# A change to a kernel

A Trainium2 kernel in raw Bass. Each change is traced through the code before it is run; then its result is given, and at the end why.

## The inputs

From the reference program:

~~~python
kernel_name = 'mk_cond_resid_d2_seqx_r4_969e3c'
~~~

The reference program's inputs, by name, type and shape:

~~~text
x: float32 [2, 1024, 256]
fside_Bx8_0: float32 [2, 8]
condB_sharedgateprob: float32 [2]
itok_B_0_2: int32 [2]
L0_cond_Wg: float32 [8, 256, 1024]
L0_cond_Wu: float32 [8, 256, 1024]
L0_cond_Wd: float32 [8, 1024, 256]
L0_cond_Sg: float32 [256, 1024]
L0_cond_Su: float32 [256, 1024]
L0_cond_Sd: float32 [1024, 256]
L1_cond_W1: float32 [256, 64]
L1_cond_b1: float32 [64]
L1_cond_v: float32 [64]
~~~

## The kernel

This version passes the check below. Parts that the changes do not touch are left out, as marked.

~~~python
import itertools
from contextlib import ExitStack
from math import prod
import concourse.bass as bass
from concourse import mybir
F32 = mybir.dt.float32
F32R = mybir.dt.float32r
I32 = mybir.dt.int32
ALU = mybir.AluOpType
ACT = mybir.ActivationFunctionType
AX_X = mybir.AxisListType.X
P = 128
# ... lines 13 to 17 left out
def cond_resid_kernel(nc, x, fside, shared_gate, prompt_type, Wg, Wu, Wd, Sg, Su, Sd, W1, b1, v, out):
    B, S, D = x.shape
# ... lines 20 to 26 left out
    PAIR = 2
# ... lines 28 to 44 left out
    NG = len(groups)
# ... lines 46 to 53 left out
    with ExitStack() as ctx:
# ... lines 55 to 137 left out
        before = sb("before", [P, P])
        after = sb("after", [P, P])
# ... lines 140 to 231 left out
        xT_copied = sem("xT_copied")
# ... lines 233 to 236 left out
        xs_split = [sem(f"xs_split{b}") for b in range(B)]
# ... lines 238 to 378 left out
        FIRST_TURN, LAST_TURN = NU + 2, NG - 1
# ... lines 380 to 388 left out
        ROUNDED = ((1, 2, 0, 4, 5, 7, 6, 3), (1, 2, 7, 6, 4, 5, 3))
        COPIED = (1, 2, 4)
# ... lines 391 to 512 left out
        def _(pool):
# ... lines 514 to 589 left out
            def parts_lo():
                pool.wait_ge(gu0_hi_done, 3)
                nc.gpsimd.tensor_tensor(w0_parts[:, 1], raw[:, 0, 3:8, 0:P], w0_parts[:, 0].bitcast(F32),
                                        ALU.subtract).then_inc(gu0_split, 1)
# ... lines 594 to 617 left out
                for m, compare in ((blk_before, ALU.is_gt), (blk_after, ALU.is_lt), (blk_same, ALU.is_equal)):
                    const(nc.gpsimd.tensor_scalar(m[:], to[:], lane[:, 0:1], None, compare))
                const(nc.gpsimd.tensor_scalar(blk_pick[:], blk_same[:], first_lane[:, 0:1], None, ALU.mult))
            def blanks():
                for side in range(NT):
                    const(nc.gpsimd.memset(v_sb[(1 - side) * A:(2 - side) * A, side:side + 1], 0.0))
                const(nc.gpsimd.iota(pos_i[:], pattern=[[P, NJ]], base=0, channel_multiplier=1))
                const(nc.gpsimd.tensor_copy(pos[:], pos_i[:]))
            def flags():
                pool.wait_ge(l1_loaded, (2 + 2 * NT) * 16)
                const(nc.gpsimd.tensor_copy(ptype[:], ptype_i[:]))
                const(nc.gpsimd.tensor_scalar(is_pre[:], ptype[:], 0.0, None, ALU.is_equal))
                const(nc.gpsimd.tensor_scalar(is_post[:], ptype[:], 1.0, None, ALU.is_equal))
                const(nc.gpsimd.tensor_scalar(w_before[:], is_post[:], -1.0, 1.0, ALU.mult, ALU.add))
                const(nc.gpsimd.tensor_scalar(w_after[:], is_pre[:], -1.0, 1.0, ALU.mult, ALU.add))
                const(nc.gpsimd.tensor_tensor(w_self[:], is_pre[:], is_post[:], ALU.add))
            def biases():
                for flag, w in ((f_before, w_before), (f_after, w_after), (f_self, w_self)):
                    const(nc.gpsimd.tensor_scalar(flag[:], w[:], 1.0, -NEG_INF, ALU.subtract, ALU.mult))
                const(nc.gpsimd.tensor_tensor(cnt_slope[:], w_before[:], w_after[:], ALU.subtract))
                const(nc.gpsimd.tensor_scalar(cnt_rest[:], w_after[:], float(S - 1), None, ALU.mult))
                const(nc.gpsimd.tensor_tensor(cnt_rest[:], cnt_rest[:], w_self[:], ALU.add))
            def mask_of(b):
                one = slice(b, b + 1)
                const(nc.gpsimd.tensor_scalar(cnt[:, b, :], pos[:], cnt_slope[:, one], cnt_rest[:, one],
                                              ALU.mult, ALU.add))
                const(nc.gpsimd.tensor_scalar(mask[:, b, :], ident[:], w_self[:, one], None, ALU.mult))
                const(nc.gpsimd.tensor_scalar(mask_part[:], before[:], w_before[:, one], None, ALU.mult))
                const(nc.gpsimd.tensor_tensor(mask[:, b, :], mask[:, b, :], mask_part[:], ALU.add))
            def mask_after(b):
                const(nc.gpsimd.tensor_scalar(mask_part[:], after[:], w_after[:, b:b + 1], None, ALU.mult))
                const(nc.gpsimd.tensor_tensor(mask[:, b, :], mask[:, b, :], mask_part[:], ALU.add))
            def block_masks(b):
                one = slice(b, b + 1)
                for m, one_way, other_way in ((blk_mask, blk_before, blk_after), (blk_mask_to, blk_after, blk_before)):
                    const(nc.gpsimd.tensor_scalar(m[:, b, :], one_way[:], w_before[:, one], None, ALU.mult))
                    const(nc.gpsimd.tensor_scalar(blk_part[:], other_way[:], w_after[:, one], None, ALU.mult))
                    const(nc.gpsimd.tensor_tensor(m[:, b, :], m[:, b, :], blk_part[:], ALU.add))
            def mask_ends(b):
                for m in (mask[:, b, :], blk_mask[:, b, :], blk_mask_to[:, b, :]):
                    const(nc.gpsimd.tensor_scalar(m, m, 1.0, -NEG_INF, ALU.subtract, ALU.mult))
            def wide_mask():
                const(nc.gpsimd.tensor_copy(ident_r[:], ident[:]))
                const(nc.gpsimd.tensor_tensor(mask_wide[:], mask[:, 1, :].unsqueeze(1).broadcast_to([P, BANK // P, P]),
                                              zero[:, 0:1].unsqueeze(2).broadcast_to([P, BANK // P, P]), ALU.add))
            def make_gates():
                pool.wait_ge(gates_loaded, 2 * 16)
                nc.gpsimd.tensor_scalar(sg_rest[:], sg[:], -1.0, 1.0, ALU.mult, ALU.add).then_inc(gate_step, 1)
                nc.gpsimd.tensor_copy(gates[:, :, E:NEXP], sg[:].unsqueeze(2)).then_inc(gate_step, 1)
                pool.wait_ge(gate_step, 2)
                nc.gpsimd.tensor_tensor(gates[:, :, 0:E], probs[:], sg_rest[:].unsqueeze(2).broadcast_to([P, B, E]),
                                        ALU.mult).then_inc(gate_step, 1)
            split_first()
            combine_pair(0)
            combine_one(2)
            make_gates()
            parts_hi()
            combine_one(3)
            parts_lo()
            for n in range(NU):
                if n == PAIR:
                    combine_one(4)
                    combine_one(5)
                elif n % PAIR == 0 and n and n + PAIR < NU:
                    combine_pair(n // PAIR + 1)
                if n < PAIR:
                    split_d(n)
                k = n // PAIR - 1
                if n % PAIR == 0:
                    if k >= 1:
                        rest_d(k)
                    if k >= 1:
                        rest_td(k - 1)
                elif k >= 0:
                    sums_d(k)
            last = NU // PAIR - 1
            rest_d(last)
            rest_td(last - 1)
            sums_d(last)
            rest_td(last)
            def rest_carry(b, n):
                half = slice(n * BANK, (n + 1) * BANK)
                pool.wait_ge(carry_exp, b * NJ + (n + 1) * BANK // P)
                nc.gpsimd.tensor_tensor(carry_low[b][:], carry[b][:, half], low_carry[:, 0:1].broadcast_to([P, BANK]),
                                        ALU.mult).then_inc(carry_masked, 1)
                pool.wait_ge(carry_masked, b * NT + n + 1)
                pool.wait_ge(carry_rounded, b * NT + n + 1)
                nc.gpsimd.tensor_tensor(carry_r[b][:, half], carry_low[b][:], carry_r[b][:, half].bitcast(F32),
                                        ALU.add).then_inc(carry_done, 1)
            def sums_h(p):
                i = NU + p * PAIR
                pool.wait_ge(h_done[1], i + 1)
                pool.wait_ge(h_done[0], i + 1)
                if p:
                    pool.wait_ge(c_split["s2"], p)
                    pool.wait_ge(sum_made["s4"], p)
                nc.gpsimd.tensor_tensor(s3[:], a_own[:], a21[p % 2][:], ALU.subtract).then_inc(sum_made["s3"], 1)
                pool.wait_ge(sum_made["s3"], p + 1)
                pool.wait_ge(h_done[1], i + 2)
                nc.gpsimd.tensor_tensor(a21[p % 2][:], a21[p % 2][:], a_own[:], ALU.add).then_inc(sum_made["s1"], 1)
                pool.wait_ge(c_split["s3"], p + 1)
                nc.gpsimd.tensor_tensor(s3[:], a_own[:], s3[:], ALU.subtract).then_inc(sum_made["s2"], 1)
                pool.wait_ge(sum_made["s2"], p + 1)
                pool.wait_ge(h_done[0], i + 2)
                pool.wait_ge(c_split["a12"], p + 1)
                nc.gpsimd.tensor_tensor(a12[:], a12[:], s3[:], ALU.subtract).then_inc(sum_made["s4"], 1)
            def join():
                joins = [0]
                def joined_to(d, t, src):
                    dst = xT[:, 1, d, t * BANK:(t + 1) * BANK]
                    joins[0] += 1
                    nc.gpsimd.tensor_tensor(dst, dst, src, ALU.add).then_inc(joined, 1)
                    pool.wait_ge(joined, joins[0])
                pool.wait_ge(emptied, LAST_TURN - FIRST_TURN)
                joined_to(1, 0, xT[:, 1, 1, BANK:2 * BANK])
                pool.wait_ge(c_split["a12"], SPS + 1)
# ... lines 734 to 747 left out
            for b in range(B):
# ... lines 749 to 751 left out
                if b == 0:
                    for p in range(SPS):
# ... lines 754 to 781 left out
                        elif p in X1_SPLIT:
# ... lines 783 to 786 left out
                            k = X1_SPLIT.index(p)
# ... lines 788 to 790 left out
            pool.wait_ge(p_done[3], NG)
# ... lines 792 to 815 left out
        def _(act):
# ... lines 817 to 821 left out
            def copy_xT(b, *blocks):
                for t, k in blocks:
                    act.wait_ge(xT_done, (b * NT + t) * KD + k + 1)
                    nc.scalar.activation(xT[:, b, k, t * BANK:(t + 1) * BANK], acc[k][t][:],
                                         ACT.Copy).then_inc(xT_copied, 1)
            def round_x(b, q):
                if (b, q) == (1, ROUNDED[1][0]):
# ... lines 829 to 836 left out
            def round_w(n):
                act.wait_ge(t_step, sums_made(n))
                if n == 2:
                    act.wait_ge(p_done[3], 1)
                if n >= WR:
                    act.wait_ge(p_done[3], n - WR + 1)
                    act.wait_ge(wq_stored[n % WR], n // WR * 16)
                s, j = n // PAIR % RAWS, n % PAIR
                part = slice(2 if n == 1 else 0, NP)
                nc.scalar.activation(weights(n)[0][:, part, :], raw[:, s, 1 + part.start:8, j * P:(j + 1) * P],
                                     ACT.Copy).then_inc(gu_hi_done, 1)
# ... lines 848 to 858 left out
            def seed(i):
                act.wait_ge(p_done[1], i + 1)
                if i >= NU + 2:
                    act.wait_ge(h_done[0], i - 1)
                elif i >= 2:
                    act.wait_ge(h_split[0], i - 1)
                elif i == 1:
                    act.wait_ge(s_done[0], SQ[6] + 1)
                nc.scalar.activation(v_ps[i % 2][:], g_ps[:], ACT.Copy).then_inc(seeded, 1)
# ... lines 868 to 872 left out
            def keep_p7(i):
                act.wait_ge(p_done[7], i + 1)
                if i > 1:
                    act.wait_ge(up1_done, i - 1)
                nc.scalar.activation(p7_sb[:], e_ps[:], ACT.Copy).then_inc(p7_copied, 1)
            def keep_v(i):
                act.wait_ge(p_done[6], i + 1)
                if i > 1:
                    act.wait_ge(gate1_done, i - 1)
                nc.scalar.activation(v_part[:], v_ps[i % 2][:], ACT.Copy).then_inc(v_copied, 1)
            def gate_second(i):
                if i == 0:
                    act.wait_ge(p_done[4], 1)
                else:
                    act.wait_ge(gate1_done, i)
                    act.wait_ge(h_done[1], i)
                nc.scalar.activation(silu1[:], gate1[:] if i else e_ps[:], ACT.Silu).then_inc(silu1_done, 1)
            def round_h(t, i):
                act.wait_ge(h_done[t], i + 1)
                if i >= HB:
                    act.wait_ge(down_done[t], i - HB + 1)
                nc.scalar.activation(h_hi[t][:, i % HB, :], h_of(t, i), ACT.Copy).then_inc(h_hi_done[t], 1)
# ... lines 895 to 954 left out
            def exp_carry(b, blocks):
                act.wait_ge(dve_l1, DVE_L1["bias", b])
                for j in blocks:
                    n, at = j * P // BANK, slice(j * P % BANK, j * P % BANK + P)
                    src = carry[b][:, j * P:(j + 1) * P]
                    if b == 0:
                        act.wait_ge(max_copied, n + 1)
                    else:
                        act.wait_ge(max_done, b * NT + n + 1)
                        src = MAXB[b][n][:, at]
                    nc.scalar.activation(carry[b][:, j * P:(j + 1) * P], src, ACT.Exp,
                                         bias=carry_bias[:, b, j:j + 1]).then_inc(carry_exp, 1)
            def round_carry(b, n):
                half = slice(n * BANK, (n + 1) * BANK)
                act.wait_ge(carry_exp, b * NJ + (n + 1) * BANK // P)
                act.wait_ge(max_done, (b + 1) * NT)
                nc.scalar.activation(carry_r[b][:, half], carry[b][:, half], ACT.Copy,
                                     scale=carry_sign[:, 0:1]).then_inc(carry_rounded, 1)
            def exp_probs(b, blocks):
                act.wait_ge(col_ready, b + 1)
                for j in blocks:
                    n, at = j * P // BANK, slice(j * P % BANK, j * P % BANK + P)
                    src = probT[b][:, j, :]
                    if b == 0:
                        act.wait_ge(dve_l1, DVE_L1[f"parg{n}", b])
                    else:
                        act.wait_ge(mask_added, n + 1)
                        src = MAXB[b][n][:, at]
                    nc.scalar.activation(probT[b][:, j, :], src, ACT.Exp,
                                         bias=score_col[:, b, j:j + 1]).then_inc(prob_done, 1)
            def first_bank(k):
                if k == 0:
                    tanh(0, 0)
                elif k == 1:
                    copy_col(0)
                elif k in (6, 7):
                    copy_max(k - 6)
            def second_bank(k):
                if k == 1:
                    copy_row(0)
            round_x(0, 1)
            round_x(0, 2)
            act.wait_ge(xT_done, KD + 1)
            nc.scalar.activation(X21[0], acc[0][1][:], ACT.Copy).then_inc(xs_hi_done[0], 1)
            act.wait_ge(xs_split[0], 1)
            copy_xT(0, BLOCK[1])
            round_x(0, 4)
            act.wait_ge(staged_g[0], 16)
            nc.scalar.activation(weights(1)[0][:, 0:2, :], raw[:, 0, 1:3, P:PAIR * P], ACT.Copy).then_inc(gu1_hi_done, 1)
            act.wait_ge(xs_split[0], 2)
            copy_xT(0, BLOCK[2])
            gate_first(0)
            round_x(0, 5)
            act.wait_ge(xs_split[0], ROUNDED[0].index(4) + 1)
# ... lines 1009 to 1047 stand in the diff
                    round_td(0)
                if i % PAIR:
                    round_td(i // PAIR)
                else:
                    round_d(i // PAIR)
            def even(i, p):
                if p:
                    round_c("s1", p - 1)
                    round_c("s2", p - 1)
                seed(i + 1)
                gate_second(i)
                first_bank(L1_STEP.get(i))
                if p:
                    round_c("s4", p - 1)
                gate_first(i + 1)
                if p == SPS:
                    round_c("s3", p)
                keep_p7(i + 1)
                round_c("a11", p)
                keep_v(i + 1)
                second_bank(L1_STEP.get(i))
            def odd(i, p):
                if p < SPS:
                    round_c("s3", p)
                if i + 1 < NG:
                    seed(i + 1)
                if p == SPS:
                    act.wait_ge(c_used["a11"], SPS)
                    nc.scalar.activation(res[:], P_BANK["a11"], ACT.Copy).then_inc(p1_kept, 1)
                gate_second(i)
                if i + 1 < NG:
                    gate_first(i + 1)
                round_c("a22", p)
                if i + 1 < NG:
                    keep_p7(i + 1)
                round_c("a12", p)
                if i + 1 < NG:
                    keep_v(i + 1)
            for p in range(SPS + 1):
                even(NU + p * PAIR, p)
                odd(NU + p * PAIR + 1, p)
            halves = [range(n * BANK // P, (n + 1) * BANK // P) for n in range(NT)]
            exp_blocks(0)
            for n in range(NT):
                exp_carry(0, halves[n])
                round_carry(0, n)
                exp_probs(0, halves[n])
            act.wait_ge(c_used["s4"], SPS)
            act.wait_ge(prob_done, NJ)
            copy_sum(0)
            tanh(1, 0)
            tanh(1, 1)
            half = slice(NJ // 2, NJ)
            nc.scalar.activation(prob_hi[:, half, :], probT[0][:, half, :], ACT.Copy).then_inc(prob_hi_done, 1)
            copy_col(1)
# ... lines 1103 to 1109 left out
            exp_probs(1, halves[0])
            round_carry(1, 1)
            exp_probs(1, halves[1])
            b, blocks = SCALED[0], PARTS[SCALED[0]][SCALED[1]]
            act.wait_ge(dve_l1, DVE_L1[f"rden{blocks.start}", b])
            act.wait_ge(pool_done, b * NJ + blocks.stop)
            for i in blocks:
                nc.scalar.activation(x2[:, b, i, :], POOLED[i % len(POOLED)][:, 0:D], ACT.Copy,
                                     scale=rden[:, b, i:i + 1]).then_inc(scaled, 1)
        @block.vector
        def _(dve):
            nc.vector.memset(blank[:].bitcast(F32), 0.0).then_inc(blank_ready, 1)
            def half_of(b, t, k):
                return xT[:, b, k, t * BANK:(t + 1) * BANK]
            def combine_x(b, q):
                a11, a12, a21, a22 = (half_of(b, t, k) for t in range(NT) for k in range(KD))
                if b:
                    dve.wait_ge(xs_split[0], len(ROUNDED[0]))
                    dve.wait_ge(x_turned, KD * NT)
                dst = sum_of(b, q)
                if q == 5:
                    ins = nc.vector.scalar_tensor_tensor(out=dst, in0=a22 if b else acc[1][1][:], scalar=-1.0, in1=a21,
                                                         op0=ALU.mult, op1=ALU.subtract)
                elif q == 7:
                    ins = nc.vector.tensor_tensor(dst, a11, a21 if b else acc[0][1][:], ALU.subtract)
                elif q == 6:
                    dve.wait_ge(s_done[b], SQ[5] + 1)
                    ins = nc.vector.scalar_tensor_tensor(out=dst, in0=sum_of(b, 5), scalar=-1.0, in1=a11,
                                                         op0=ALU.mult, op1=ALU.subtract)
                else:
                    dve.wait_ge(s_done[b], SQ[6] + 1)
                    ins = nc.vector.tensor_tensor(dst, a12, sum_of(b, 6), ALU.subtract)
                ins.then_inc(s_done[b], 1)
            def turn_x(k, t):
                half = slice(t * BANK, (t + 1) * BANK)
                dve.wait_ge(x_cut_loaded[k], P // CUT * 16)
                nc.vector.transpose(xT[:, 1, k, half], x_cut[:, k, half]).then_inc(x_turned, 1)
            def rest_x(b, q):
                dve.wait_ge(xs_hi_done[b], ROUNDED[b].index(q) + 1)
                nc.vector.tensor_tensor(xs_lo[b][:, XQ[q], :], x_source(b, q),
                                        xs_hi[b][:, XQ[q], :].bitcast(F32), ALU.subtract).then_inc(xs_split[b], 1)
            def rest_w(n):
                dve.wait_ge(gu_hi_done, n)
                hi, lo = weights(n)
                s, j = n // PAIR % RAWS, n % PAIR
                part = slice(2 if n == 1 else 0, NP)
                nc.vector.tensor_tensor(lo[:, part, :], raw[:, s, 1 + part.start:8, j * P:(j + 1) * P],
                                        hi[:, part, :].bitcast(F32), ALU.subtract).then_inc(gu_split, 1)
            rest_x(0, 1)
            rest_x(0, 2)
            dve.wait_ge(xs_hi_done[0], ROUNDED[0].index(0) + 1)
            nc.vector.tensor_copy(half_of(0, 1, 0), acc[0][1][:]).then_inc(xT_own, 1)
            nc.vector.tensor_tensor(X21[1], acc[0][1][:], X21[0].bitcast(F32), ALU.subtract).then_inc(xs_split[0], 1)
            dve.wait_ge(xs_hi_done[0], ROUNDED[0].index(4) + 1)
# ... lines 1164 to 1175 stand in the diff
            rest_w(1)
            rest_x(0, 6)
            COMBINE_X1 = {X1_AT + 2 * k: (q,) for k, q in enumerate(SQ)}
            TURN_X1 = {X1_AT - 8 + 2 * k * NT + 2 * t: (k, t) for k in range(KD) for t in range(NT)}
            REST_X1 = {X1_AT + 9 + 2 * k: (q,) for k, q in enumerate(ROUNDED[1])}
            def gate_of(i):
                b, n = groups[i][:2]
                e = uses[n][0]
                return gates[:, b, e:e + 1]
            def second_gate(i):
                dve.wait_ge(p_done[4], i + 1)
                dve.wait_ge(v_copied, i)
                if i:
                    dve.wait_ge(silu1_done, i)
                nc.vector.tensor_tensor(gate1[:], e_ps[:], v_part[:], ALU.add).then_inc(gate1_done, 1)
# ... lines 1191 to 1197 stand in the diff
                dve.wait_ge(silu1_done, i + 1)
                if i:
                    dve.wait_ge(up1_done, i)
                else:
                    dve.wait_ge(p_done[3], 1)
                if i >= NU:
                    r, p = i - NU, (i - NU) // PAIR
                    if i == NU:
                        dve.wait_ge(gu_split, NU - 1)
                        dve.wait_ge(gu0_split, 3)
                        dve.wait_ge(d_split, NU)
                        dve.wait_ge(td_split, NU // PAIR)
                    if r % PAIR == 0:
                        dst = a21[p % 2]
                        if p >= 2:
                            dve.wait_ge(c_split["s1"], p - 1)
                    else:
                        dst = a_own
                        dve.wait_ge(c_split["a11"], p + 1)
                        if p < SPS:
                            dve.wait_ge(sum_made["s3"], p + 1)
                else:
                    dst = h1
                    if i:
                        dve.wait_ge(h_split[1], i)
                    else:
                        dve.wait_ge(gate_step, 3)
                nc.vector.scalar_tensor_tensor(out=dst[:], in0=silu1[:], scalar=gate_of(i), in1=up1[:] if i else UP0_BANK[:],
                                               op0=ALU.mult, op1=ALU.mult).then_inc(h_done[1], 1)
            def hidden_first(i):
                if i == 0:
                    dve.wait_ge(gate_step, 3)
                dve.wait_ge(silu0_done, i + 1)
                dve.wait_ge(p_done[3] if i else p_done[6], i + 1)
                if i < NU:
                    dst = v_ps[i % 2][:]
                else:
                    r, p = i - NU, (i - NU) // PAIR
                    if r % PAIR == 0:
                        dst = a_own[:]
                        if p:
                            dve.wait_ge(c_split["a22"], p)
                            dve.wait_ge(sum_made["s2"], p)
                    else:
                        dst = a12[:]
                        if p:
                            dve.wait_ge(c_split["s4"], p)
                nc.vector.scalar_tensor_tensor(out=dst, in0=silu0[:, i % 2, :], scalar=gate_of(i),
                                               in1=v_ps[i % 2][:], op0=ALU.mult, op1=ALU.mult).then_inc(h_done[0], 1)
            def rest_c(q, p):
                src = {"a11": a_own, "a22": a_own, "a12": a12, "s1": a21[p % 2], "s2": s3,
                       "s3": a21[p % 2] if p == SPS else s3, "s4": a12}[q]
                hi, lo = home(q, p)
                dve.wait_ge(c_hi_done[q], p + 1)
# ... lines 1252 to 1261 left out
            def rest_h(t, i):
                dve.wait_ge(h_hi_done[t], i + 1)
                nc.vector.tensor_tensor(h_lo[t][:, i % HB, :], h_of(t, i), h_hi[t][:, i % HB, :].bitcast(F32),
                                        ALU.subtract).then_inc(h_split[t], 1)
# ... lines 1266 to 1297 left out
                step_done("before", b, nc.vector.tensor_tensor_scan(
                    row_before[b][:, 1:P], row[b][:, 0:P - 1], row[b][:, 0:P - 1], NEG_INF, ALU.max, ALU.max))
                step_done("after", b, nc.vector.tensor_tensor_scan(
                    row_after[b][:, P - 2::-1], row[b][:, P - 1:0:-1], row[b][:, P - 1:0:-1], NEG_INF,
                    ALU.max, ALU.max))
# ... lines 1303 to 1352 left out
                    mask[:, b, :].unsqueeze(1).broadcast_to([P, k, P]), ALU.add))
            def block_weights(b):
                dve.wait_ge(e_done, b + 1)
                dve.wait_ge(diag_zeroed, b + 1)
                step_done("ediag", b, nc.vector.tensor_tensor(
                    e_diag[b][:, :, 0:3 * NJ:NJ], e_blk[:, b, :].unsqueeze(2).broadcast_to([P, NJ, 3]),
                    zero[:, 0:1].unsqueeze(2).broadcast_to([P, NJ, 3]), ALU.add))
            def turn_x1(b, k, t):
                tok = slice(t * BANK, (t + 1) * BANK)
                dve.wait_ge(acc_read[t], KD * (b + 1))
                nc.vector.transpose(x1_cut[b][:, k, :, t * NJ // NT:(t + 1) * NJ // NT, :].rearrange("p c j d -> p j c d"),
                                    xT[:, b, k, tok].rearrange("p (j c d) -> p j c d", c=P // CUT, d=CUT)
                                    ).then_inc(x1_turned[b], 1)
            def rest_sum(b):
                dve.wait_ge(sum_rounded, b + 1)
                nc.vector.scalar_tensor_tensor(out=blk_sum[:, b, :], in0=SUM[b], scalar=low_sum[:, 0:1],
                                               in1=blk_sum[:, b, :].bitcast(F32), op0=ALU.mult,
                                               op1=ALU.add).then_inc(sum_copied, 1)
            def finish(b, *parts):
                for k in parts:
                    blocks = PARTS[b][k]
                    j, n = blocks.start, b * NJ + blocks.start
                    some, at = slice(j, blocks.stop), slice(j % HEAD, j % HEAD + len(blocks))
                    pair = POOLED_PAIR[n // HEAD % len(POOLED_PAIR)]
                    dve.wait_ge(pool_done, b * NJ + blocks.stop)
                    step_done(f"den{j}", b, nc.vector.tensor_tensor(den[:, b, some], pair[:, at, D], cnt[:, b, some],
                                                                    ALU.mult))
                    after_step(f"den{j}", b)
                    step_done(f"rden{j}", b, nc.vector.reciprocal(rden[:, b, some], den[:, b, some]))
                    if (b, k) == SCALED:
                        continue
                    after_step(f"rden{j}", b)
                    for i in blocks:
                        nc.vector.scalar_tensor_tensor(out=x2[:, b, i, :], in0=pair[:, i % HEAD, 0:D],
                                                       scalar=rden[:, b, i:i + 1], in1=x1[b][:, i, 0:D],
                                                       op0=ALU.mult, op1=ALU.add).then_inc(out_done, 1)
            def second_layer(k):
                if k == 1:
                    dve.wait_ge(const_step, CONST_STEPS)
                    block_maxima(0)
                elif k == 2:
                    maxima_beside(0)
                elif k == 3:
                    carry_biases(0)
                    max_joins(0)
                elif k == 4:
                    negative_maxima(0)
                    negative_parts(0)
                elif k in (5, 6):
                    spread_out(0, k - 5)
            def second_layer_bank(k):
                if k == 3:
                    carried_maxima(0)
                    block_args(0)
                elif k in (6, 7):
# ... lines 1408 to 1420 stand in the diff
            rest_h(0, 1)
            hidden_second(1)
            second_up(2)
            second_gate(2)
            for i in range(PAIR, NU):
                if i == PAIR:
                    rest_h(1, 1)
                else:
                    second_gate(i)
                    second_up(i)
                hidden_second(i)
                if i - 1 in round_at:
                    rest_w(round_at[i - 1])
                hidden_first(i)
                rest_h(1, i)
                rest_h(0, i)
                if i in TURN_X1:
                    turn_x(*TURN_X1[i])
                for q in COMBINE_X1.get(i, ()):
                    combine_x(1, q)
                for q in REST_X1.get(i, ()):
                    rest_x(1, q)
            def even(i, p):
                second_gate(i)
                if i == ADD_AT:
                    add_acc(1)
                empty(i - 1)
                second_up(i)
                hidden_second(i)
                second_layer_bank(L1_STEP.get(i))
                if p == 0:
                    c12, c22 = into("s4", 1), into("s1", 1)
                    nc.vector.tensor_tensor(c12, c12, c22, ALU.subtract).then_inc(x_less, 1)
                else:
                    rest_c("s1", p - 1)
                    rest_c("s2", p - 1)
                hidden_first(i)
                if p:
                    rest_c("s4", p - 1)
                if p == SPS:
                    rest_c("s3", p)
                rest_c("a11", p)
                second_layer(L1_STEP.get(i))
            def odd(i, p):
                second_gate(i)
                empty(i - 1)
                second_up(i)
                hidden_second(i)
                if p == 0:
                    add_acc(0)
                rest_c("s3", p)
                hidden_first(i)
                rest_c("a22", p)
                rest_c("a12", p)
                if i in TURN_X1_0:
                    turn_x1(0, *TURN_X1_0[i])
            def last_odd(i, p):
                second_gate(i)
                second_up(i)
                hidden_second(i)
# ... lines 1481 to 1501 left out
            even(NG - PAIR, SPS)
            last_odd(NG - 1, SPS)
# ... lines 1504 to 1520 left out
        def _(pe):
# ... lines 1522 to 1537 left out
            def product(q, i, ps, start):
                b = groups[i][0]
                if i == first_of_b[b]:
                    pe.wait_ge(xs_split[b], XQ[q] + 1)
                elif i == 1:
                    pe.wait_ge(xs_split[0], ROUNDED[0].index(q) + 1)
# ... lines 1544 to 1546 left out
            def first_group(first_half):
# ... lines 1548 to 1555 left out
                for ps, w, t, signals in steps:
                    for k in range(KD):
                        if ps is g_ps:
                            pe.wait_ge(gu0_split, 1)
                            pe.wait_ge(xs_split[0], k + 1)
                        elif ps is v_ps[0]:
                            pe.wait_ge(gu0_split, 2)
                        elif ps is e_ps and k == 0:
                            pe.wait_ge(xs_split[0], ROUNDED[0].index(0) + 1)
                        elif ps is e_ps:
                            pe.wait_ge(xs_split[0], ROUNDED[0].index(4) + 1)
                        else:
                            pe.wait_ge(xT_copied, COPIED.index(4) + 1)
# ... lines 1569 to 1583 left out
            def gate_end(i):
                pe.wait_ge(seeded, i)
                product(2, i, g_ps, False)
            def p7(i):
                if i == 1:
                    pe.wait_ge(gu_split, i)
                    pe.wait_ge(silu1_done, 1)
                else:
                    pe.wait_ge(gate1_done, i - 1)
                if i - 1 in bank_users:
                    pe.wait_ge(*bank_users[i - 1][0])
                product(7, i, e_ps, True)
            def p6(i):
                product(6, i, v_ps[i % 2], False)
# ... lines 1598 to 1603 left out
            def p3(i):
                pe.wait_ge(up1_done, i)
                product(3, i, v_ps[i % 2], False)
            def down(t, i):
                b, n, first, end = groups[i]
                pe.wait_ge(d_split, n + 1)
                if first and b == 0:
                    pe.wait_ge(xs_split[0], len(ROUNDED[0]))
                    pe.wait_ge(xT_own, 1)
                    pe.wait_ge(xT_copied, len(BLOCK))
# ... lines 1614 to 1636 left out
            def last_down(f, t):
                k, q = SP0 + SPS, (("a11", "s3"), ("a12", "a22"))[f][t]
                if f == 0 and t == 0:
                    pe.wait_ge(wd_fetched[k % DR], (SPS // DR + 1) * 16)
                    pe.wait_ge(silu0_done, NG)
                    pe.wait_ge(h_done[0], NG - 1)
                elif f == 0:
                    pe.wait_ge(res_step, 1)
                    pe.wait_ge(gate1_done, NG - 1)
# ... lines 1646 to 1730 left out
            def bank_free(n):
# ... lines 1732 to 1737 left out
                elif n >= len(POOLED):
                    if n - len(POOLED) in BY_ACT:
                        pe.wait_ge(scaled, BY_ACT.index(n - len(POOLED)) + 1)
# ... lines 1741 to 1766 left out
                    n = b * NJ + j
                    if first:
                        bank_free(n)
                    pe.wait_ge(carry_done, b * NT + j * P // BANK + 1)
                    mm = nc.tensor.matmul(POOLED[n % len(POOLED)][:, 0:XA], carry_r[b][:, j * P:(j + 1) * P],
                                          blk_sum[:, b, :], start=first, stop=not first, skip_group_check=True)
                    if not first:
                        mm.then_inc(pool_done, 1)
            bank_users = {0: ((tanh_done, 1), None),
                          1: ((col_ready, 1), (row_copied, 2)),
                          3: ((dve_l1, DVE_L1["earg", 0]), None),
                          6: ((dve_l1, DVE_L1["parg0", 0]), None),
                          7: ((dve_l1, DVE_L1["parg1", 0]), None)}
            bank_users = {i: bank_users[k] for i, k in L1_STEP.items() if k in bank_users}
            def first_bank(k):
                if k not in (None, 2, 4, 5):
                    pe.wait_ge(gate1_done, L1_AT + L1_EVERY * k)
                if k == 0:
                    attn(0, 0)
                elif k == 1:
                    score_cols(0, 0)
                elif k == 3:
                    spread_blocks(0)
                elif k in (6, 7):
                    spread_maxima(0, k - 6)
            def second_bank(k):
                if k == 1:
                    pe.wait_ge(silu0_done, L1_AT + L1_EVERY * k + 2)
                    score_rows(0)
            pe.wait_ge(blank_ready, 1)
            keep_busy(7, *v_ps)
            pe.wait_ge(ident_ready, 1)
            transpose_x(0)
            keep_busy(2, *v_ps)
            transpose_x(1)
            first_group(True)
            gate_start(1)
            first_group(False)
            gate_end(1)
            p7(1)
            p6(1)
            for i in range(1, NG):
                if i == L1_AT:
                    pe.wait_ge(const_step, CONST_STEPS)
                p4(i)
                if i + 1 < NG:
                    gate_start(i + 1)
                p5(i)
                first_bank(L1_STEP.get(i))
                if i >= NU + LAG:
                    p = (i - NU) // PAIR - 1
                    if i % PAIR == 0:
                        own_sum("a11", p)
                        own_sum("s3", p)
                    else:
# ... lines 1822 to 1835 stand in the diff
                    last_down(0, 0)
                if i >= NU + LAG:
                    turn_sum(i)
                elif i >= LAG:
                    down(1, i - LAG)
            last_down(0, 1)
            last_down(1, 0)
            last_down(1, 1)
            block_sums(0)
            attn(1, 0)
            attn(1, 1)
            score_cols(1, 0)
            score_cols(1, 1)
            pool_probs(0, range(1))
            pool_carries(0, range(1))
            score_rows(1)
            pool_probs(0, range(1, 2))
            pool_carries(0, range(1, 2))
            transpose_x1(1, 0)
            spread_blocks(1)
            transpose_x1(1, 1, 2, 3)
            pick_maxima()
            pool_probs(0, range(2, 4))
            pool_carries(0, range(2, 4))
            block_sums(1)
            add_mask(0)
            for j in range(4, NJ, HEAD):
                pool_probs(0, range(j, j + HEAD))
                pool_carries(0, range(j, j + HEAD))
            add_mask(1)
            for j in range(0, NJ, 2 * HEAD):
                pool_carries(1, range(j, j + HEAD), first=True)
                pool_probs(1, range(j, j + HEAD), first=False)
                pool_probs(1, range(j + HEAD, j + 2 * HEAD))
                pool_carries(1, range(j + HEAD, j + 2 * HEAD))
_INS = ["x", "fside_Bx8_0", "condB_sharedgateprob", "itok_B_0_2", "L0_cond_Wg", "L0_cond_Wu", "L0_cond_Wd",
        "L0_cond_Sg", "L0_cond_Su", "L0_cond_Sd", "L1_cond_W1", "L1_cond_b1", "L1_cond_v"]
def kernel(**inputs):
    import numpy as np
    import concourse.bacc as bacc
    from concourse.bass_utils import run_bass_kernel_spmd
    nc = bacc.Bacc("TRN2", target_bir_lowering=False, num_devices=1)
    arrays, args = {}, []
    for name in _INS:
        a = np.ascontiguousarray(inputs[name])
        arrays[f"in_{name}"] = a
        args.append(nc.dram_tensor(f"in_{name}", a.shape, mybir.dt.from_np(a.dtype), kind="ExternalInput").ap())
    args.append(nc.dram_tensor("out_x", inputs["x"].shape, F32, kind="ExternalOutput").ap())
    cond_resid_kernel(nc, *args)
    return run_bass_kernel_spmd(nc, [arrays], core_ids=[0]).results[0]["out_x"]
~~~

## The check

Each version is built for the chip and then run in the instruction-level simulator with its race detector on. The run must end, and the outputs must be finite and agree with the reference within bounds. A version can fail by a data race, a semaphore race, a deadlock, NaN or inf, wrong values, a read of memory that it has not written, or a refusal by the build. The simulator fills memory that was never written with NaN and refuses most reads of bytes that still belong to an earlier tile. The race detector takes semaphore waits and drains, with what follows from them, as order. Queue order serves between TensorE's matmuls and transposes, except in the row-tile case below; on another engine it does not order a compute instruction's write after an earlier compute instruction's read, whatever the distance. It also counts as data races, when nothing orders them, two engines on one PSUM bank and 32-partition quadrant, reads included; two matmuls from different row tiles of one tiling mode into one bank and quadrant; and two Pool instructions in which different Q7 cores both read or both write the same 16 partitions, the cores being counted from each operand's start partition. A wait on an engine's compute instruction covers its earlier compute instructions. Most reads of SBUF or PSUM bytes last written under another tensor's name are refused, padding included.

## Change 1, to the kernel above

~~~diff
--- before.py
+++ after.py
@@ -1009,39 +1009,48 @@
             copy_xT(0, BLOCK[4])
             round_x(0, 7)
             round_w(1)
+            gate_second(0)
             seed(1)
             round_x(0, 6)
-            gate_second(0)
             round_w(2)
             keep_p7(1)
             gate_first(1)
             round_h(0, 0)
             keep_v(1)
+            seed(2)
             round_x(0, 3)
-            seed(2)
             round_w(3)
-            gate_second(1)
             keep_p7(2)
             gate_first(2)
             round_h(1, 0)
             keep_v(2)
             round_h(0, 1)
+            gate_second(1)
             seed(3)
             round_h(1, 1)
+            gate_second(2)
+            round_w(4)
             ROUND_X1 = {X1_AT + 8 + 2 * k: (q,) for k, q in enumerate(ROUNDED[1])}
             for i in range(PAIR, NU):
-                if i > PAIR:
+                if i > 2 * PAIR:
                     seed(i + 1)
-                gate_second(i)
-                if i == PAIR:
-                    round_w(4)
+                    gate_second(i)
                 gate_first(i + 1)
-                round_h(1, i)
-                keep_p7(i + 1)
-                round_h(0, i)
-                keep_v(i + 1)
+                if i < 2 * PAIR:
+                    keep_p7(i + 1)
+                    round_h(1, i)
+                    keep_v(i + 1)
+                    round_h(0, i)
+                else:
+                    round_h(1, i)
+                    keep_p7(i + 1)
+                    round_h(0, i)
+                    keep_v(i + 1)
                 if i in round_at:
                     round_w(round_at[i])
+                if i < 2 * PAIR:
+                    seed(i + 2)
+                    gate_second(i + 1)
                 for q in ROUND_X1.get(i, ()):
                     round_x(1, q)
                 if i == PAIR:
@@ -1164,12 +1173,12 @@
             dve.wait_ge(xT_own, 1)
             combine_x(0, 5)
             rest_x(0, 4)
+            dve.wait_ge(xT_copied, COPIED.index(1) + 1)
+            dve.wait_ge(xs_split[0], ROUNDED[0].index(0) + 1)
+            combine_x(0, 7)
             dve.wait_ge(gu1_hi_done, 1)
             nc.vector.tensor_tensor(weights(1)[1][:, 0:2, :], raw[:, 0, 1:3, P:PAIR * P],
                                     weights(1)[0][:, 0:2, :].bitcast(F32), ALU.subtract).then_inc(gu1_split, 1)
-            dve.wait_ge(xT_copied, COPIED.index(1) + 1)
-            dve.wait_ge(xs_split[0], ROUNDED[0].index(0) + 1)
-            combine_x(0, 7)
             rest_x(0, 5)
             combine_x(0, 6)
             rest_x(0, 7)
@@ -1191,7 +1200,7 @@
             def second_up(i):
                 dve.wait_ge(p_done[5], i + 1)
                 dve.wait_ge(p7_copied, i)
-                if 1 <= i <= PAIR:
+                if i == PAIR:
                     dve.wait_ge(h_done[1], i)
                 nc.vector.tensor_tensor(up1[:], v_ps[i % 2][:], p7_sb[:], ALU.add).then_inc(up1_done, 1)
             def hidden_second(i):
@@ -1408,13 +1417,13 @@
                     prob_args(0, k - 6)
             hidden_first(0)
             rest_w(2)
+            rest_h(0, 0)
+            second_gate(1)
             dve.wait_ge(xT_copied, COPIED.index(2) + 1)
             combine_x(0, 3)
-            rest_h(0, 0)
-            second_gate(1)
-            hidden_second(0)
             second_up(1)
             rest_x(0, 3)
+            hidden_second(0)
             rest_w(3)
             hidden_first(1)
             rest_h(1, 0)
@@ -1822,14 +1831,17 @@
                         own_sum("s2", p)
                 elif i >= LAG:
                     down(0, i - LAG)
-                if i + 1 < NG:
+                if i == 1:
+                    p7(i + 1)
                     gate_end(i + 1)
-                if i > 1:
+                    p6(i + 1)
                     p3(i)
-                if i + 1 < NG:
+                elif i + 1 < NG:
+                    gate_end(i + 1)
+                    p3(i)
                     p7(i + 1)
                     p6(i + 1)
-                if i == 1:
+                else:
                     p3(i)
                 second_bank(L1_STEP.get(i))
                 if i == NG - 1:
~~~

### Trace

**Step 1, the hunks.**
- ACT prologue: `gate_second(0)` moves before `seed(1)`, `seed(2)` before `round_x(0, 3)`, `gate_second(1)` after `round_h(0, 1)`. `gate_second(2)` and `round_w(4)` leave the loop. Touched: `silu1`, `v_ps`, `silu1_done`, `seeded`.
- ACT loop: trips 2 and 3 put `keep_p7` before `round_h(1, i)` and `keep_v` before `round_h(0, i)`, then run `seed(i + 2)` and `gate_second(i + 1)` at the end.
- DVE: `combine_x(0, 7)` moves before the `gu1_split` subtract.
- `second_up`: the `h_done[1]` wait stays only for i = 2.
- DVE: `rest_h(0, 0)` and `second_gate(1)` move before `combine_x(0, 3)`; `hidden_second(0)` moves after `rest_x(0, 3)`.
- PE: at i = 1 `p7(2)` moves before `gate_end(2)`; from i = 2 `p3(i)` precedes `p7(i + 1)` as before.

**Step 2, are the ACT calls still made once each, in order?** PAIR = 2.
- Seeds: 1, 2, 3 in the prologue. Trip 2 gives `seed(4)`, trip 3 `seed(5)`, trip 4 none (`i > 2 * PAIR` is false), trip 5 `seed(6)`, and so on to `seed(NU)`.
- `gate_second`: 0, 1, 2, then 3 and 4 from trips 2 and 3, then 5 from trip 5.
- `seeded` and `silu1_done` keep their meaning.

**Step 3, does the early `gate_second(0)` stall?** It waits `p_done[4] >= 1`. The printed waits of `first_group` are `gu0_split`, `xs_split[0]` up to 4, and `xT_copied >= 3`. `round_x(0, 4)` is earlier on ACT and `copy_xT(0, BLOCK[4])` is also earlier. None of these needs `seed(1)`. Some lines of `first_group` are left out.

**Step 4, DVE `combine_x(0, 7)` earlier.** It still waits `xT_copied >= 1` and `xs_split[0] >= 3`, and reads a11 and `acc[0][1]`. The lost cover is `gu1_hi_done >= 1`. `rest_x(0, 4)` just before already waited `xs_hi_done[0] >= 4`, covering ACT through `round_x(0, 4)`. Only the weight rounding is no longer covered, and it touches `raw` and `weights(1)`. The order 5, 7, 6, 3 of `s_done` stands.

**Step 5, does the first part of the new order deadlock?**
- DVE after `hidden_first(0)`: `rest_w(2)` needs `round_w(2)`, which needs `p_done[3] >= 1`.
- `rest_h(0, 0)` needs `round_h(0, 0)`, which follows `keep_p7(1)` and `gate_first(1)`. `p7(1)` needs `gu_split >= 1` and `silu1_done >= 1`, both earlier.
- `second_gate(1)` needs `v_copied >= 1`. `p6(1)` wants `xs_split[0] >= 7`, given by `rest_x(0, 6)`, already issued. Sum 3 is not needed.
- `seed(2)` needs `p_done[1] >= 3` and `h_split[0] >= 1`. PE issues `gate_start(2)` after `p4(1)`, and `rest_w(2)` is already behind DVE.
- `rest_x(0, 3)` waits for `round_x(0, 3)`, directly after `seed(2)`.
- `second_up(1)` needs `p5(1)` and `p7_copied >= 1`. Its old wait `h_done[1] >= 1` would now be circular, and it is gone.

That prefix moves.

**Step 6, PE at i = 1.** `p7(2)` waits `gate1_done >= 1`, which is the end of the `e_ps` read. `gate_end(2)` waits `seeded >= 2`. `p6(2)` accumulates into `v_ps[0]` after that seed. `p3(1)` waits `up1_done >= 1` and, through `product`, `xs_split[0] >= 8`. ACT `keep_p7(2)` waits `up1_done >= 1`, then `round_h(1, 0)` waits `h_done[1] >= 1`. That comes from `hidden_second(0)`, which asks only `silu1_done >= 1`, `p_done[3] >= 1` and `gate_step >= 3`. `keep_v(2)` follows. `hidden_first(1)` needs `p_done[3] >= 2`, which is `p3(1)`.

No cycle.

**Step 7, the second part of the prologue.** `gate_second(1)` waits `gate1_done >= 1` and `h_done[1] >= 1`. `hidden_second(1)` then sees `silu1_done >= 2`. `seed(3)` needs `gate_start(3)` and `h_split[0] >= 2`; `rest_h(0, 1)` stands before `hidden_second(1)` on DVE. `round_h(1, 1)` waits `h_done[1] >= 2`. `gate_second(2)` waits `gate1_done >= 2`. DVE's `second_up(2)` and `second_gate(2)` precede `rest_h(1, 1)` and need only `p5(2)`, `p4(2)`, `p7_copied >= 2` and `v_copied >= 2`, all of which are before this point on ACT.

**Step 8, is `up1` overwritten while it is read?** Queue order on DVE does not order a write after a read.
- i = 1: `hidden_second(0)` reads `UP0_BANK`, not `up1`, so the removed wait guarded nothing there.
- i = 2: `h_done[1] >= 2` is kept.
- i = 3: `keep_p7(3)` now precedes `round_h(1, 2)`, so `p7_copied` no longer covers the reader. But `rest_h(1, 2)` on DVE waits `h_hi_done[1] >= 3`, after `h_done[1] >= 3`, before `second_up(3)`. The same line serves i = 4 and later.

**Step 9, `silu1`, `gate1`, `h1`, `p7_sb`, `v_part`.** `gate_second(i)` holds on `h_done[1] >= i`; `second_gate(i)` on `silu1_done >= i`; `hidden_second(1)` on `h_split[1] >= 1`. `keep_p7(3)` holds on `up1_done >= 2` and `keep_v(3)` on `gate1_done >= 2`. Each names the last reader.

**Step 10, does `down` reach `UP0_BANK` before `hidden_second(0)` has read it?** `down(0, 0)` waits `xs_split[0] >= 8`. In the old order this covered `hidden_second(0)`; now `rest_x(0, 3)` comes first, so that cover is lost if `UP0_BANK` is an accumulator bank (its definition is left out). `own_sum(..., p)` with `p = (i - NU) // PAIR - 1` at `i >= NU + LAG` needs LAG of at least 2. So `p5(2)` precedes `down(0, 0)` on PE. It adds to `v_ps[0]`, which `keep_v(2)` must have saved, and ACT runs `keep_v(2)` after `round_h(1, 0)`, which waited `h_done[1] >= 1`. The body of `p5` is left out, but its result is only right with that `v_copied` wait. The chain covers the read.

**Step 11, `v_ps` and `silu0`.** `seed(2)` overwrites `v_ps[0]` after `h_split[0] >= 1`, `seed(4)` after `h_split[0] >= 3`, `seed(5)` after 4. `gate_first(3)` and `gate_first(4)` rewrite `silu0` slots 1 and 0, whose readers ACT already waited for in `round_h(0, 1)` and `round_h(0, 2)`.

**Step 12, trips 2 and 3.** Trip 2: `gate_first(3)` needs `gate_end(3)`, which has `seeded >= 3`. `seed(4)` needs `gate_start(4)` at PE i = 3, behind `down(0, 0)` and `down(1, 0)`, which need `d_split >= 1`, Pool's `split_d(0)`. `gate_second(3)` needs `second_gate(3)`: `v_copied >= 3` is met. These now precede `round_td(0)` and `round_d(1)`. `down(0, 2)`, which wants `d_split >= 3`, comes on PE at i = 4 or later. Trip 3: `seed(5)` and `gate_second(4)` need only `p4(4)` and `gate_start(5)`, which precede it. Pool issues `combine_one(4)`, `combine_one(5)` and `combine_pair(3)` before `rest_d(1)`, so the weights do not hang on the delayed roundings. Trip 4 resumes the old order.

**Step 13, weighing.** No printed line yields a cycle or an uncovered overwrite. The riskiest access is the later read of `UP0_BANK` by `hidden_second(0)`, closed by `act.wait_ge(h_done[t], i + 1)` in `round_h(1, 0)` ahead of `keep_v(2)`. If that chain were missing in `p5`, a data race would come first. The forecast is a pass.

Verdict before the run: it passes the check (chance of passing: 82 in 100).

### Result

The version passed the check. It also gave the right result on a Trainium2 chip.

## Why change 1 passed

A near version deadlocked:

~~~text
DeadlockException: Deadlock detected!
simulate(): machine quiescent with 8 timeline(s) still parked — deadlock:
  Core 0: DVE waits for an instruction of its own.
  Core 0: DVE is stuck at I-6342 (TensorTensor, kernel.py:1205): h_done1 (Sem173) is 0 and must be >= 1. DVE I-6348 (TensorScalarPtr, kernel.py:1234) would add 1, but comes 3 instructions after this wait, on the same engine; 143 more instructions would add to it.
  Core 0: SP is stuck at I-237 (DMACopy, kernel.py:411): gu_split (Sem152) is 2 and must be >= 3. DVE I-6350 (TensorTensor, kernel.py:1165) would add 1, but comes 4 instructions after I-6342, where DVE is stuck; 68 more instructions would add to it.
[cut]
~~~

From that version to this one:

~~~diff
--- before.py
+++ after.py
@@ -673,6 +673,6 @@
             make_gates()
             parts_hi()
+            combine_one(3)
             parts_lo()
-            combine_one(3)
             for n in range(NU):
                 if n == PAIR:
@@ -1201,5 +1201,5 @@
                 dve.wait_ge(p_done[5], i + 1)
                 dve.wait_ge(p7_copied, i)
-                if 1 <= i <= PAIR:
+                if i == PAIR:
                     dve.wait_ge(h_done[1], i)
                 nc.vector.tensor_tensor(up1[:], v_ps[i % 2][:], p7_sb[:], ALU.add).then_inc(up1_done, 1)
~~~

The easiest place to break was DVE's new order: `second_up(1)`, `rest_x(0, 3)`, `hidden_second(0)`. At i = 1 the old condition `if 1 <= i <= PAIR:` makes `second_up(1)` wait for `h_done[1]` to reach 1. Only `hidden_second` adds to that semaphore, and its first call now comes later on the same queue. The deciding rule comes from the code, with the in-order VectorE queue of the Trainium skill's PSUM page: an engine cannot pass its own wait on an increment it issues later. `if i == PAIR:` drops the wait at i = 1 and keeps it at i = 2.

The near version kept the old condition. Its message shows DVE at I-6342 with `h_done1` at 0 and 1 required, while DVE I-6348 behind it would add 1. SP is a follower: `gu_split` is 2, and DVE I-6350, likely `rest_w(3)`, would make it 3. The Pool hunk is not what the message blames.

The removed wait protected nothing at i = 1, because `hidden_second(0)` reads `UP0_BANK[:]`, not `up1`. The kernel before the change could keep it, since `hidden_second(0)` then stood ahead of `second_up(1)`. For i = 3, `rest_h(1, 2)` has already waited `h_hi_done[1]` at 3, which follows `h_done[1]` at 3.

The trace in hindsight. The forecast was right. Step 5 decided it: it named the wait that "would now be circular", and step 8 showed its removal safe for `up1`.

Step 7 is false in "need only": `second_up(2)` also waits `h_done[1]` at 2 and `second_gate(2)` waits `silu1_done` at 2. Both are met by earlier work, `hidden_second(1)` and `gate_second(1)`.

Step 8 is too wide in "The same line serves i = 4 and later": the printed `even` and `odd` call no `rest_h`, so that line serves only up to i = NU. The change does not touch the order at later indices.

Step 12 is false in "Trip 4 resumes the old order": trip 4 issues neither `seed` nor `gate_second`, as step 2 counted; they return at trip 5. Its "need only" for trip 3 is false too: `seed(5)` also waits `h_split[0]` at 4, and `gate_second(4)` waits `gate1_done` at 4 and `h_done[1]` at 4. `round_h(0, 3)`, ahead of them on ACT, lets `rest_h(0, 3)` meet the first, and `round_h(1, 3)` has already waited for the last.

Step 10 inferred a `v_copied` wait in the left-out `p5` and took `UP0_BANK` as possibly an accumulator bank. Steps 3, 11 and 12 also lean on left-out bodies or `LAG`. The pass settles those doubts for the simulator; the chip result shows only right output.

To carry over. When a consumer such as `second_up(1)` is moved ahead of a producer on the same in-order queue, check each wait in it for an increment that only the later call makes, and drop such a wait only after finding which buffer it guarded at that index.
